# A change to a kernel

A Trainium2 kernel in raw Bass. Each change is traced through the code before it is run; then its result is given, and at the end why.

## The inputs

The reference program's inputs, by name, type and shape:

~~~text
x: float32 [8, 64, 256, 256]
L0_conv_mlp1_w: float32 [192, 64]
L0_conv_mlp1_b: float32 [192]
L0_conv_mlp2_w: float32 [64, 64]
L0_conv_mlp2_b: float32 [64]
L0_conv_sa1_w: float32 [64, 64]
L0_conv_sa2_w: float32 [128, 64]
L0_conv_bn_gamma: float32 [64]
L0_conv_bn_beta: float32 [64]
L1_conv_w1_real: float32 [64, 64, 32, 32]
L1_conv_w1_imag: float32 [64, 64, 32, 32]
L1_conv_w2_real: float32 [64, 64, 32, 32]
L1_conv_w2_imag: float32 [64, 64, 32, 32]
~~~

## The kernel

This version passes the check below. Parts that the changes do not touch are left out, as marked.

~~~python
from contextlib import ExitStack
import concourse.bass as bass
from concourse import mybir
import numpy as np
F32 = mybir.dt.float32
ACT = mybir.ActivationFunctionType
ALU = mybir.AluOpType
AX_X = mybir.AxisListType.X
P = 128
B, C, H, W = 8, 64, 256, 256
M1, M2 = 32, 32
NPIX = H * W
EPS = 1e-5
HALF = H // 2
NS = 4
DIRS = ((0, 1, 2, 3), (2, 3, 0, 1))
TR = 16
NT = H // TR
# ... lines 19 to 27 stand in the diff
CG = 8
NG = C // CG
OFF = {}
def constants():
    parts = []
    def put(name, a):
        a = np.asarray(a, np.float64)
        full = np.zeros((P, a.shape[1]))
        full[: a.shape[0]] = a
        OFF[name] = (sum(q.shape[1] for q in parts), a.shape[1])
        parts.append(full)
    p = np.arange(P)
    c = p % C
    put("ident", np.eye(P))
    put("group", 0.25 * (c[:, None] // 2 == c[None, :] // 2))
    put("chan", 0.5 * (c[:, None] == c[None, :]))
    put("halfones", np.full((P, P), 0.5))
    put("ones", np.ones((P, P)))
    dmask = np.zeros((P, NS))
    for branch in range(2):
        for q in range(4):
            dmask[branch * C + q * 16: branch * C + (q + 1) * 16, DIRS[branch][q]] = 1
# ... lines 50 to 55 stand in the diff
    row = np.arange(H)
    frow = np.zeros((P, 2, C))
    for par in range(2):
        k = np.arange(par, NM, 2)
        a = th * np.outer(np.arange(P), k)
        frow[:, par, :len(k)] = np.cos(a)
        frow[:, par, NP:NP + len(k)] = np.sin(a)
    put("frow", frow.reshape(P, -1))
    col = np.arange(W)
    a = 2 * np.pi / W * np.outer(col, np.arange(M2))
    cc, ss = np.cos(a), np.sin(a)
    fc = np.concatenate([cc, -ss, cc, -ss], 1)
    fs = np.concatenate([-ss, -cc, ss, cc], 1)
    fcol = np.stack([fc, fs], 1).reshape(2, P, 2, 4 * M2).transpose(1, 0, 2, 3)
    put("fcol", fcol.reshape(P, -1))
    kx = np.concatenate([np.arange(M1), np.arange(-M1, 0)])
    ar = th * np.outer(kx, row)
    put("irow", np.concatenate([np.cos(ar), -np.sin(ar)], 0))
    wt = np.where(np.arange(M2) == 0, 1.0, 2.0)[:, None] / NPIX
    ac = 2 * np.pi / W * np.outer(np.arange(M2), col)
    ih = np.concatenate([wt * np.cos(ac), -wt * np.sin(ac)], 0)
    put("icol", np.block([[ih, np.zeros_like(ih)], [np.zeros_like(ih), ih]]))
    return np.concatenate(parts, 1).astype(np.float32)
CONST = constants()
def program(nc, x, w1m, b1m, w2m, b2m, sa1, sa2, gamma, beta, wr1, wi1, wr2, wi2, const, out):
    top = ExitStack()
# ... lines 82 to 94 stand in the diff
            return psum[first:first + parts, n * 512:n * 512 + cols]
        def sb(ctx, name, shape):
            return ctx.enter_context(nc.sbuf_tensor(name, shape, F32))
        def table(ctx, names):
            t = sb(ctx, "tab_" + "_".join(names), [P, sum(OFF[n][1] for n in names)])
            at, got = 0, {}
            for n in names:
                o, k = OFF[n]
# ... lines 103 to 110 stand in the diff
        mrow = sb(top, "mrow", [1, B * C])
        ph = ExitStack()
        with ph:
            NX = 4
            XT = [sb(ph, f"stat_x{i}", [P, TR * W]) for i in range(NX)]
            stats = sb(ph, "stats", [P, NQ * NT * 8 * 6])
            raw = sb(ph, "raw", [P, NQ, 6])
            st = sb(ph, "st", [P, 6, B])
            ecol = sb(ph, "ecol", [P, NQ * NT * 2])
            erow = sb(ph, "erow", [P, NQ * 2])
            junk = sb(ph, "junk", [P, W])
            names = ["ident", "group", "chan", "halfones", "ones", "dmask", "spread", "npix"]
            T = table(ph, names)
            ident, group, chan, halfones, ones, dmask, spread, npix = (T[n][0] for n in names)
# ... lines 125 to 139 left out
            at = sb(ph, "at", [C, B])
# ... lines 141 to 147 left out
            s_x = [sem(f"stat_loaded{i}") for i in range(NX)]
            stat_dve, stat_act = sem("stat_dve_done"), sem("stat_act_done")
            edge_order = sem("edge_order")
            weights = sem("weights_loaded")
            with nc.Block() as block:
                @block.sync
                def _(sp):
                    with sp.Fori(0, NQ) as q:
                        for t in range(NT):
                            sp.wait_ge(stat_dve, q * NT + t + 1)
                            sp.wait_ge(stat_act, q * NT + t + 1)
# ... lines 159 to 162 left out
                def _(pool):
                    for n in names:
                        pool.dma_start(T[n][0], T[n][1]).then_inc(weights, 16)
                    for j in range(2):
                        pool.dma_start(w1d[:, j, :], w1m[0:P, :]).then_inc(weights, 16)
                        pool.dma_start(w2d[:, j, :], w2m).then_inc(weights, 16)
                        for n, v in enumerate((b2m, gamma, beta)):
                            pool.dma_start(vec[j * C:(j + 1) * C, n:n + 1],
                                           v.rearrange("(p a) -> p a", a=1)).then_inc(weights, 16)
                    pool.dma_start(sa1s[:, :], sa1).then_inc(weights, 16)
# ... lines 173 to 180 stand in the diff
                    act.sem_inc(stat_act, NX)
                    act.sem_inc(edge_order, 1)
                    with act.Fori(0, NQ) as b:
                        k = 0
                        for t in range(NT):
                            act.wait_ge(s_x[t % NX], b * (NT // NX * 16) + (t // NX + 1) * 16)
                            xt = XT[t % NX][:, :].rearrange("p (r w) -> p r w", w=W)
                            todo = [(xt[:, :, 0], ecol, b * (NT * 2) + t * 2, TR),
                                    (xt[:, :, W - 1], ecol, b * (NT * 2) + t * 2 + 1, TR)]
                            if t == 0:
                                todo.append((xt[:, 0, :], erow, b * 2, W))
                            if t == NT - 1:
                                todo.append((xt[:, TR - 1, :], erow, b * 2 + 1, W))
                            for src, dst, idx, width in todo:
                                act.wait_ge(edge_order, b * (NT * 2 + 2) + k + 1)
                                act.activation(junk[:, 0:width], src, ACT.Copy,
                                               accum_out=dst[:, bass.ds(idx, 1)]).then_inc(edge_order, 1)
                                k += 1
                            act.wait_ge(edge_order, b * (NT * 2 + 2) + k + 1)
                            act.sem_inc(stat_act, 1)
                @block.vector
                def _(dve):
                    dve.sem_inc(stat_dve, NX)
                    for b in range(NQ):
                        for t in range(NT):
                            dve.wait_ge(s_x[t % NX], b * (NT // NX * 16) + (t // NX + 1) * 16)
                            for q in range(8):
                                at = (b * NT + t) * 48 + q * 6
                                last = nc.vector.bn_stats(stats[:, at:at + 6], XT[t % NX][:, q * 512:(q + 1) * 512])
                            last.then_inc(stat_dve, 1)
                        dve.wait_ge(stat_dve, NX + (b + 1) * NT)
                        nc.vector.bn_aggr(raw[:, b, 0:2], stats[:, b * NT * 48:(b + 1) * NT * 48])
                    dve.wait_ge(edge_order, NQ * (NT * 2 + 2) + 1)
# ... lines 214 to 226 left out
            prep = sem("prep")
# ... lines 228 to 230 left out
            with nc.Block() as block:
                @block.tensor
                def _(pe):
# ... lines 234 to 236 left out
                    nc.tensor.transpose(bank(3, P, C), sa2s[:, :], ident).then_inc(prep, 1)
                    pe.wait_ge(prep, at_("spread"))
                    for d in range(2):
                        last = nc.tensor.matmul(bank(6 + d, NQ * 6), spread[:, d * P:(d + 1) * P],
                                                raw[:, :, :].rearrange("p b k -> p (b k)"), start=True, stop=True)
                    last.then_inc(prep, 1)
                    pe.wait_ge(prep, at_("group_mean"))
                    nc.tensor.matmul(bank(4, B), group, mean, start=True, stop=True).then_inc(prep, 1)
                    pe.wait_ge(prep, at_("group_var"))
                    nc.tensor.matmul(bank(5, B), group, sm[:, 3, :], start=True, stop=True).then_inc(prep, 1)
# ... lines 247 to 254 left out
                    for q in range(4):
# ... lines 256 to 261 left out
                        last = nc.tensor.matmul(o, npix[0:1, :], b1r[:, k], start=False, stop=True)
# ... lines 263 to 280 left out
                    for b in range(B):
                        last = nc.tensor.matmul(psum[:, b * 256:(b + 1) * 256],
# ... lines 283 to 297 left out
                def _(dve):
# ... lines 299 to 306 left out
                    for d in range(2):
                        last = v.tensor_copy(st[:, :, d::2],
# ... lines 309 to 357 left out
                    v.reciprocal(col[:, 7:8], psum[:, 3585:3586]).then_inc(prep, 1)
# ... lines 359 to 375 left out
                    v.tensor_copy(params[:, 0:B, 2], bank(4, B)).then_inc(prep, 1)
# ... lines 377 to 381 left out
                    for d, (edge, sg) in enumerate(((23, 1.0), (23, -1.0), (22, 1.0), (22, -1.0))):
                        last = v.scalar_tensor_tensor(out=td[:, d, :], in0=sm[:, edge, :], scalar=sg,
                                                      in1=sm[:, 31, :], op0=ALU.mult, op1=ALU.add)
                    last.then_inc(prep, 1)
                    dve.wait_ge(prep, at_("pool_copy"))
                    v.tensor_copy(asb[:, :], psum[0:B, 0:C]).then_inc(prep, 1)
# ... lines 388 to 397 left out
                    v.tensor_tensor(soft[:, 0, :], soft[:, 3, :], soft[:, 4, :], ALU.add).then_inc(prep, 1)
# ... lines 399 to 406 left out
                    v.tensor_scalar(sm[:, 13, :], bank(1, B), b1c[:, :], None, ALU.add).then_inc(prep, 1)
# ... lines 408 to 416 left out
                    v.tensor_scalar(sm[:, 15, :], bank(3, B), vec[:, 0:1], None, ALU.add).then_inc(prep, 1)
                    dve.wait_ge(prep, at_("cbr"))
                    v.tensor_tensor(params[:, 0:B, 3], sm[:, 15, :], r, ALU.mult).then_inc(prep, 1)
                    dve.wait_ge(prep, at_("rhs"))
                    for b in range(B):
                        last = v.tensor_tensor(rhs[:, b, :, :], w2s[:, b, :].unsqueeze(1).to_broadcast([P, NS, C]),
                                               mb[:, b, :].unsqueeze(2).to_broadcast([P, NS, C]), ALU.mult)
                    last.then_inc(prep, 1)
                    dve.wait_ge(prep, at_("wall"))
                    mats = psum[:, 0:B * 256].rearrange("p (b d o) -> p b d o", b=B, d=NS)
                    for b in range(B):
                        for half, slot, d in LAYOUT:
                            h = slice(half * C, (half + 1) * C)
                            v.tensor_scalar(wall[h, b, slot * C:(slot + 1) * C], mats[h, b, d, :],
                                            sm[h, 6, b:b + 1], None, ALU.mult)
# ... lines 432 to 462 stand in the diff
                body(ITER - 1, True)
            with nc.Block() as block:
                @block.sync
# ... lines 466 to 505 stand in the diff
                    pe.sem_inc(conv_done, NX)
                    with pe.Fori(0, ITER) as i:
                        for n in range(NI):
# ... lines 509 to 629 stand in the diff
                    pe.wait_ge(n2_tab, 32)
                    for b in range(B):
# ... lines 632 to 639 stand in the diff
                    nc.scalar.activation(sv[:, 7, :], sv[:, 6, :], ACT.Sqrt).then_inc(n2, 1)
# ... lines 641 to 659 stand in the diff
                    dve.wait_ge(n2, 8)
                    v.scalar_tensor_tensor(out=norm2[:, 1, :], in0=sv[:, 4, :], scalar=-float(NPIX),
                                           in1=norm2[:, 0, :], op0=ALU.mult, op1=ALU.mult)
        KEPT = 4
        x1_kept = [sb(top, f"x1_tile{i}", [P, 2, CG, W]) for i in range(KEPT)]
        ph = ExitStack()
        with ph:
            T = table(ph, ["ident", "frow", "fcol"])
            ident = T["ident"][0]
            frow = T["frow"][0].rearrange("p (a m) -> p a m", a=2)
            fcol = T["fcol"][0].rearrange("p (a k m) -> p a k m", a=2, k=2)
            NX, XW = KEPT, x1_kept
            ED = [[sb(ph, f"fwd_{n}{i}", [P, CG, W]) for n in ("sum", "diff")] for i in range(2)]
            RS = [sb(ph, f"fwd_rows{i}", [P, 512]) for i in range(2)]
# ... lines 674 to 676 left out
            tab, loaded = sem("fwd_tables"), [sem(f"fwd_loaded{i}") for i in range(NX)]
            sum_done, diff_done = sem("fwd_sum"), sem("fwd_diff")
            row_done, row_out, tr_done, tr_out = (sem("fwd_" + n) for n in ("row", "row_out", "tr", "tr_out"))
            col_done, col_act, col_dve = (sem("fwd_" + n) for n in ("col", "col_act", "col_dve"))
            cur, neg_done, modes_stored = (sem("fwd_" + n) for n in ("cur", "neg", "stored"))
# ... lines 682 to 689 left out
                return g // 4 if g % 4 == 2 and g // 4 < PARTS else None
            with nc.Block() as block:
                @block.sync
                def _(sp):
                    for n in ("ident", "frow", "fcol"):
                        sp.dma_start(*T[n]).then_inc(tab, 16)
                    with sp.Fori(0, B // 2) as i:
                        for G0 in range(2 * NG):
                            sp.wait_ge(sum_done, i * (2 * NG) + G0 + 1)
                            sp.wait_ge(diff_done, i * (2 * NG) + G0 + 1)
# ... lines 700 to 706 stand in the diff
                @block.tensor
                def _(pe):
                    pe.sem_inc(row_done, 8)
                    pe.sem_inc(tr_done, 2)
                    pe.wait_ge(tab, 48)
                    def rows(i, n):
                        G0, cp = n // 4, n % 4
                        if cp == 0:
                            pe.wait_ge(sum_done, i * (2 * NG) + G0 + NX + 1)
                            pe.wait_ge(diff_done, i * (2 * NG) + G0 + NX + 1)
                        pe.wait_ge(row_out, i * (2 * NR) + n + 1)
                        for par in range(2):
                            last = nc.tensor.matmul(bank(n % 2, 512, C, par * C), frow[:, par, :],
                                                    ED[G0 % 2][par][:, 2 * cp:2 * cp + 2, :],
                                                    start=True, stop=True)
                        last.then_inc(row_done, 1)
                    def transposes(i, n):
                        pe.wait_ge(row_out, i * (2 * NR) + 2 + n + 1)
                        pe.wait_ge(tr_out, i * (2 * NR) + n + 1)
                        for q in range(4):
                            at = (2 + n % 2) * 512 + q * P
                            last = nc.tensor.transpose(psum[:, at:at + P], RS[n % 2][:, q * P:(q + 1) * P], ident)
                        last.then_inc(tr_done, 1)
                    def columns(c, buf, m, first=False):
# ... lines 731 to 737 left out
                        for p in range(4 * m, min(4 * m + 4, 17)):
                            wide = 2 if p < 16 else 1
                            at = (4 + m % 4) * 512 + p % 4 * P
                            for q in range(4):
                                a, k = q // 2, q % 2
                                mode = k * 2 * NP + 2 * p
                                last = nc.tensor.matmul(
# ... lines 745 to 747 left out
                        last.then_inc(col_done, 1)
                    def body(i, first):
                        for j in range(2):
                            c, skip = i * 2 + j - 1, first and j == 0
                            one = first and j == 1
# ... lines 753 to 788 left out
                def _(act):
                    act.sem_inc(row_out, 2)
                    def copies(c, m, first=False):
# ... lines 792 to 796 left out
                        for par, slot, count, sign, pos in col_copies(m):
                            dst, src = col_views(m, par, slot, count, sign, pos)
                            last = nc.scalar.activation(dst, src, ACT.Copy, scale=ncur[par * C:(par + 1) * C, 0:1])
# ... lines 800 to 825 left out
                def _(dve):
# ... lines 827 to 833 left out
                    def take(c, cs):
                        nc.vector.tensor_copy(ncur[:, :], norm2[:, :, cs].rearrange("p a b -> p (a b)")).then_inc(cur, 1)
                        dve.wait_ge(cur, c + 1)
                    def copies(c, m, first=False):
# ... lines 838 to 840 left out
                        for par, slot, count, sign, pos in col_copies(m):
                            dst, src = col_views(m, par, slot, count, sign, pos)
                            last = nc.vector.tensor_scalar(dst, src, ncur[par * C:(par + 1) * C, 0:1], None, ALU.mult)
# ... lines 844 to 850 left out
                    def body(i, first):
                        sums_of(i, 0)
                        for j in range(2):
# ... lines 854 to 858 left out
                            for n in range(j * NR, (j + 1) * NR):
# ... lines 860 to 865 left out
                                for par in range(2):
                                    last = nc.vector.tensor_copy(dst[:, :, :, par::2],
# ... lines 868 to 890 left out
        ph = ExitStack()
        with ph:
# ... lines 893 to 895 left out
            loaded = [sem(f"mode_loaded{i}") for i in range(2)]
            stored = [sem(f"mode_stored{i}") for i in range(2)]
# ... lines 898 to 900 left out
            with nc.Block() as block:
# ... lines 902 to 913 left out
                def _(pe):
                    pe.sem_inc(mixed, 2)
                    pe.wait_ge(zero, 1)
                    for s in range(2):
                        with pe.Fori(0, 4) as i:
                            for j in range(2):
# ... lines 920 to 922 left out
                                for ky in range(M2):
                                    for k in range(4):
                                        kx = k if s == 0 else 3 - k
                                        at = j * 2048 + ky * C
                                        last = nc.tensor.matmul(psum[32 * k:32 * k + 2 * B, at:at + C],
# ... lines 928 to 931 left out
                def _(act):
# ... lines 933 to 935 left out
                    def imag(s, cw, j):
                        act.dma_start(WT[j][1:P:2, :, :], views[s][1][:, :, bass.ds(cw * P, P)]
                                      ).then_inc(loaded[j], 16)
                    imag(0, 0, 0)
                    imag(0, 1, 1)
                    def body(s, i, final):
                            for j in range(2):
# ... lines 943 to 947 left out
                                act.wait_ge(stored[j], i * 64 + 256 * s + 16)
                                nc.scalar.activation(YS[j][:, 0:1024], psum[:, j * 2048:j * 2048 + 1024],
                                                     ACT.Copy).then_inc(out_act, 1)
                                act.wait_ge(out_act, i * 2 + j + 8 * s + 3)
                                act.wait_ge(out_dve, i * 2 + j + 8 * s + 3)
                                for k in range(4):
                                    act.dma_start(yd[:, bass.ds((i * 2 + j) * 4 + 32 * s + k, 1), :, :]
                                                  .rearrange("q k m c -> q (k m c)"),
                                                  YS[j][32 * k:32 * k + 2 * B, :]).then_inc(stored[j], 16)
# ... lines 957 to 960 left out
                    for j in range(2):
                        act.wait_ge(stored[j], 8 * 64 + 16)
                @block.vector
                def _(dve):
                    dve.sem_inc(out_dve, 2)
                    nc.vector.memset(psum[:, :], 0.0).then_inc(zero, 1)
                    for s in range(2):
                        with dve.Fori(0, 4) as i:
                            for j in range(2):
                                dve.wait_ge(mixed, i * 2 + j + 8 * s + 3)
                                dve.wait_ge(stored[j], i * 64 + 256 * s + 16)
                                nc.vector.tensor_copy(YS[j][:, 1024:2048], psum[:, j * 2048 + 1024:j * 2048 + 2048]
                                                      ).then_inc(out_dve, 1)
        ph = ExitStack()
        with ph:
            T = table(ph, ["irow", "icol", "sign"])
# ... lines 977 to 982 left out
            TS = [sb(ph, f"inv_t{i}", [P, W]) for i in range(2)]
            tab, y_loaded = sem("inv_tables"), sem("inv_y_loaded")
            loaded = [sem(f"inv_loaded{i}") for i in range(NX)]
            stored = [sem(f"inv_stored{i}") for i in range(NX)]
            x_free = sem("inv_x_free")
            y_mean, y_ready, row_done, row_out, col_done, added = (
                sem("inv_" + n) for n in ("y_mean", "y", "row", "row_out", "col", "added"))
            NR = C // 2
            def batch(i, j):
                return B - 1 - j - i * 2 if isinstance(i, int) else i * -2 + (B - 1 - j)
            def group_at(n):
                return (n + KEPT) % NG * CG
            with nc.Block() as block:
                @block.sync
                def _(sp):
                    for n in ("irow", "icol", "sign"):
                        sp.dma_start(*T[n]).then_inc(tab, 16)
                    def body(i, first):
                        for j in range(2):
                            sp.wait_ge(y_ready, i * 2 + j + 1)
                            for n, dst in enumerate((YA, YB)):
                                for half in range(2):
                                    q = half if n == 0 else 1 - half
                                    sp.dma_start(dst[half * C:(half + 1) * C, :, :],
                                                 yd[bass.ds(batch(i, j) * 2 + q, 1), :, :, :]
                                                 .rearrange("q k m c -> (q k) m c")).then_inc(y_loaded, 16)
                            for g in range(NG):
                                G0 = j * NG + g
                                if first and G0 < KEPT:
                                    sp.sem_inc(loaded[g], 32)
                                    continue
                                sp.wait_ge(x_free, i * (2 * NG) + G0 + 1)
# ... lines 1015 to 1021 stand in the diff
                    with sp.Fori(1, B // 2) as i:
                        body(i, False)
                @block.tensor
                def _(pe):
                    pe.sem_inc(row_done, 2 * NR)
                    pe.sem_inc(col_done, 2)
                    pe.wait_ge(tab, 48)
                    with pe.Fori(0, B // 2) as i:
                        def rows(n):
                            j, o = n // NR, group_at(n % NR // 4) + n % 4 * 2
# ... lines 1032 to 1037 left out
                        def cols(n):
                            pe.wait_ge(row_out, i * (2 * NR) + 2 + n + 1)
                            pe.wait_ge(added, i * (2 * NR) + n + 1)
                            for a in range(2):
                                last = nc.tensor.matmul(bank(n % 2 * 2 + a), TS[n % 2][:, a * P:(a + 1) * P], icol,
                                                        start=True, stop=True)
                            last.then_inc(col_done, 1)
# ... lines 1045 to 1050 left out
                def _(act):
                    act.sem_inc(row_out, 2)
                    act.sem_inc(y_ready, 1)
                    act.wait_ge(tab, 48)
                    with act.Fori(0, B // 2) as i:
                        for j in range(2):
# ... lines 1057 to 1061 left out
                            for n in range(j * NR, (j + 1) * NR):
                                act.wait_ge(row_done, i * (2 * NR) + 2 * NR + n + 1)
                                act.wait_ge(col_done, i * (2 * NR) + n + 1)
                                nc.scalar.activation(TS[n % 2][:, :], bank(6 + n % 2, W), ACT.Copy).then_inc(row_out, 1)
                @block.vector
                def _(dve):
                    dve.sem_inc(added, 2)
                    with dve.Fori(0, B // 2) as i:
                        for n in range(2 * NR):
                            if n in (0, NR - 2):
                                j = int(n > 0)
                                dve.wait_ge(y_loaded, (i * 2 + j) * 64 + 64)
                                nc.vector.tensor_tensor(YA[0:1, 0, :], YA[0:1, 0, :],
                                                        mrow[:, bass.ds(batch(i, j) * C, C)],
                                                        ALU.add).then_inc(y_mean, 1)
                            G0, cp = n // 4, n % 4
                            xw = XW[G0 % NX][:, :, 2 * cp:2 * cp + 2, :].rearrange("p a c w -> p a (c w)")
                            if cp == 0:
                                dve.wait_ge(loaded[G0 % NX], i * (2 * NG // NX * 32) + G0 // NX * 32 + 32)
                            dve.wait_ge(col_done, i * (2 * NR) + 2 + n + 1)
                            nc.vector.tensor_tensor(xw, xw, psum[:, n % 2 * 1024:n % 2 * 1024 + 1024]
                                                    .rearrange("p (a k) -> p a k", a=2), ALU.add).then_inc(added, 1)
                @block.gpsimd
                def _(pool):
                    pool.sem_inc(x_free, NX)
                    with pool.Fori(0, B // 2) as i:
                        for G0 in range(2 * NG + 1):
                            if G0 < 2 * NG:
                                pool.wait_ge(added, i * (2 * NR) + 2 + 4 * (G0 + 1))
                                for a in range(2):
                                    pool.dma_start(out_rows[a * P:(a + 1) * P,
                                                            bass.ds(batch(i, G0 // NG) * C + group_at(G0), CG), :],
                                                   XW[G0 % NX][:, a, :, :]).then_inc(stored[G0 % NX], 16)
                            if G0 >= 1:
                                G1 = G0 - 1
                                pool.wait_ge(stored[G1 % NX], i * (2 * NG // NX * 32) + (G1 // NX + 1) * 32)
# ... lines 1098 to 1112 left out
        args.append(nc.dram_tensor(name, a.shape, F32, kind="ExternalInput").ap())
# ... lines 1114 to 1119 left out
~~~

## The check

Each version is built for the chip and then run in the instruction-level simulator with its race detector on. The run must end, and the outputs must be finite and agree with the reference within bounds. A version can fail by a data race, a semaphore race, a deadlock, NaN or inf, wrong values, a read of memory that it has not written, or a refusal by the build. The simulator fills memory that was never written with NaN and refuses most reads of bytes that still belong to an earlier tile. The race detector takes semaphore waits and drains, with what follows from them, as order. Queue order serves between TensorE's matmuls and transposes, except in the row-tile case below; on another engine it does not order a compute instruction's write after an earlier compute instruction's read, whatever the distance. It also counts as data races, when nothing orders them, two engines on one PSUM bank and 32-partition quadrant, reads included; two matmuls from different row tiles of one tiling mode into one bank and quadrant; and two Pool instructions in which different Q7 cores both read or both write the same 16 partitions, the cores being counted from each operand's start partition. A wait on an engine's compute instruction covers its earlier compute instructions. Most reads of SBUF or PSUM bytes last written under another tensor's name are refused, padding included.

## Change 1, to the kernel above

~~~diff
--- before.py
+++ after.py
@@ -19,9 +19,8 @@
 NQ = B // 2
 SP_ = 8
 SC = SP_ * W
-MR = 2 * SP_
 LAYOUT = ((0, 0, 2), (1, 0, 1), (0, 1, 0), (1, 1, 3))
-PITCH = W + 1
+PITCH = W + 2
 NM = M1 + 1
 NP = (NM + 1) // 2
 KX = 2 * M1
@@ -50,6 +49,8 @@
     put("dmask", dmask)
     spread = np.stack([1.0 * (p[:, None] == d * C + c[None, :]) for d in range(2)], 1)
     put("spread", spread.reshape(P, -1))
+    both = np.stack([0.5 * ((p[:, None] // C == d) & (c[:, None] // 2 == c[None, :] // 2)) for d in range(2)], 1)
+    put("both", both.reshape(P, -1))
     put("sign", np.stack([np.where(p < C, 1.0, -1.0)] * 2, 1))
     put("npix", np.full((1, B), float(NPIX)))
     th = 2 * np.pi / H
@@ -82,13 +83,13 @@
     with top:
         def sem(name):
             return top.enter_context(nc.semaphore(name))
-        x1 = nc.dram_tensor("x1_scratch", (B, H, C, W), F32, kind="Internal").ap()
+        x1 = nc.dram_tensor("x1_scratch", (NQ, H, 2, C, W), F32, kind="Internal").ap()
         xd = nc.dram_tensor("modes_in", (P, B, 2, KX, M2), F32, kind="Internal").ap()
         yd = nc.dram_tensor("modes_out", (2 * B, KX, M2, C), F32, kind="Internal").ap()
         xd_part = xd.rearrange("(c a) b r k m -> a c b r k m", a=2)
         x_bc = x.rearrange("b c h w -> (b c) (h w)")
         x_rows = x.rearrange("b c h w -> (b c) h w")
-        x1_rows = x1.rearrange("b h c w -> h b (c w)")
+        x1_rows = x1.rearrange("q h e c w -> h q e (c w)")
         out_rows = out.rearrange("b c h w -> h (b c) w")
         psum = top.enter_context(nc.psum_tensor("psum", [P, 4096], F32))
         def bank(n, cols=512, parts=P, first=0):
@@ -103,8 +104,8 @@
                 got[n] = (t[:, at:at + k], const[:, o:o + k])
                 at += k
             return got
-        params = sb(top, "params", [P, B + 1, 4])
-        wall = sb(top, "wall", [P, B + 1, P])
+        params = sb(top, "params", [P, B, 4])
+        wall = sb(top, "wall", [P, B, P])
         sums = sb(top, "sums", [P, B * NT])
         sqs = sb(top, "sqs", [P, B * NT])
         norm2 = sb(top, "norm2", [P, 2, B])
@@ -173,8 +174,6 @@
                     pool.dma_start(sa2s[:, :], sa2).then_inc(weights, 16)
                     pool.dma_start(b1c[:, :], b1m[0:P].rearrange("(p a) -> p a", a=1)).then_inc(weights, 16)
                     pool.dma_start(b1r[:, :], b1m[0:P].rearrange("(a p) -> a p", a=1)).then_inc(weights, 16)
-                    pool.memset(wall[:, B, :], 0.0)
-                    pool.memset(params[:, B, :], 0.0)
                     pool.wait_ge(weights, 16 * (len(names) + 14))
                 @block.scalar
                 def _(act):
@@ -432,31 +431,33 @@
         ph = ExitStack()
         with ph:
             NX = 4
-            XT = [sb(ph, f"mix_x{i}", [P, MR + 1, PITCH]) for i in range(NX)]
+            OWN = SP_ + 2
+            TAPS = SP_ + 1
+            U = [sb(ph, f"mix_u{i}", [P, OWN * PITCH]) for i in range(NX)]
+            V = [sb(ph, f"mix_v{i}", [P, TAPS * PITCH]) for i in range(NX)]
             XC = [sb(ph, f"centred{i}", [P, SC]) for i in range(NX)]
             G = [sb(ph, f"gated{i}", [P, SC]) for i in range(NX)]
-            XO = [sb(ph, f"mix_out{i}", [P, SC]) for i in range(2)]
-            SQ = sb(ph, "square", [P, SC])
-            one = sb(ph, "one", [P, MR + 1])
-            wcur = [sb(ph, f"wcur{i}", [P, P]) for i in range(2)]
+            one = sb(ph, "one", [P, OWN, 2])
+            wcur = [sb(ph, f"wcur{i}", [P, 2, P]) for i in range(2)]
             pcur = [sb(ph, f"pcur{i}", [P, 6]) for i in range(2)]
             loaded = [sem(f"mix_loaded{i}") for i in range(NX)]
-            stored = [sem(f"mix_stored{i}") for i in range(2)]
-            one_set = sem("mix_one_set")
-            doubled, padded, batch_ready = sem("mix_doubled"), sem("mix_padded"), sem("mix_batch_ready")
+            stored = [sem(f"mix_stored{i}") for i in range(NX)]
+            one_set, batch_ready = sem("mix_one_set"), sem("mix_batch_ready")
+            padded, low_done, up_done, doubled = (sem("mix_" + n) for n in ("padded", "v_low", "v_up", "doubled"))
             xc_done, sig_done, conv_done, sq_done = (sem("mix_" + n) for n in ("xc", "sig", "conv", "sq"))
-            h_done, o_done, xc_dve = sem("mix_h"), sem("mix_o"), sem("mix_xc_dve")
-            NB = H // MR
+            h_done, o_done = sem("mix_h"), sem("mix_o")
+            NB = H // SP_
             NI = 2 * NB
-            ITER = B // 2
-            x1_par = x1.rearrange("b (r e) c w -> b (e c) r w", e=2)
-            def split(n):
-                return n % 2 == 1
+            ITER = NQ // 2
+            SHIFT = PITCH + 1
+            x1_out = x1.rearrange("q h e c w -> q (e c) h w")
+            def rows_of(t):
+                return t[:, :].rearrange("p (r w) -> p r w", w=PITCH)
             def loaded_by(i, n):
                 q, t = n % NX, n % NB
                 edge = 16 if q in (0, NX - 1) else 0
-                batch = NB // NX * 32 + edge
-                return i * (2 * batch) + n // NB * batch + (t // NX + 1) * 32 + (edge if q == 0 or t == NB - 1 else 0)
+                pair = NB // NX * 16 + edge
+                return i * (2 * pair) + n // NB * pair + (t // NX + 1) * 16 + (edge if q == 0 or t == NB - 1 else 0)
             def iterations(engine, body):
                 with engine.Fori(0, ITER - 1) as i:
                     body(i, False)
@@ -466,40 +467,45 @@
                 def _(sp):
                     with sp.Fori(0, ITER) as i:
                         for n in range(NI):
-                            ch = bass.ds((i * 2 + n // NB) * C, C)
-                            t, xt = n % NB, XT[n % NX]
+                            pair, u = bass.ds((i * 2 + n // NB) * P, P), rows_of(U[n % NX])
+                            t = n % NB
                             sp.wait_ge(conv_done, i * NI + n + 1)
-                            sp.wait_ge(sig_done, i * NI + n + 1)
-                            r0 = t * MR - 1
-                            lo = max(r0, 0)
-                            sp.dma_start(xt[0:C, lo - r0:MR // 2 + 1, 1:W + 1],
-                                         x_rows[ch, lo:r0 + MR // 2 + 1, :]).then_inc(loaded[n % NX], 16)
-                            hi = min(r0 + MR + 2, H)
-                            sp.dma_start(xt[C:P, MR // 2:hi - r0 - 1, 0:W],
-                                         x_rows[ch, r0 + 1 + MR // 2:hi, :]).then_inc(loaded[n % NX], 16)
+                            r0 = t * SP_ - 1
+                            lo, hi = max(r0, 0), min(r0 + OWN, H)
+                            sp.dma_start(u[:, lo - r0:hi - r0, 1:W + 1],
+                                         x_rows[pair, lo:hi, :]).then_inc(loaded[n % NX], 16)
                             if t == 0:
-                                sp.dma_start(xt[0:C, 0:1, 1:W + 1], x_rows[ch, 0:1, :]).then_inc(loaded[n % NX], 16)
+                                sp.dma_start(u[:, 0:1, 1:W + 1], x_rows[pair, 0:1, :]).then_inc(loaded[n % NX], 16)
                             if t == NB - 1:
-                                sp.dma_start(xt[C:P, MR:MR + 1, 0:W], x_rows[ch, H - 1:H, :]
+                                sp.dma_start(u[:, OWN - 1:OWN, 1:W + 1], x_rows[pair, H - 1:H, :]
                                              ).then_inc(loaded[n % NX], 16)
-                    for k in range(2):
-                        sp.wait_ge(stored[k], B * NB // 2 * 16 + 16)
+                    for k in range(NX):
+                        sp.wait_ge(stored[k], ITER * NI // NX * 16 + 16)
                 @block.gpsimd
                 def _(pool):
-                    nc.gpsimd.memset(one[:, :], 1.0).then_inc(one_set, 1)
+                    nc.gpsimd.memset(one[:, :, :], 1.0).then_inc(one_set, 1)
                     pool.wait_ge(one_set, 1)
-                    def pad(i, n):
-                        pool.wait_ge(doubled, i * NI + n + 1)
-                        for half, to, of in ((0, 0, 1), (1, W, W - 1)):
-                            h = slice(half * C, (half + 1) * C)
-                            last = nc.gpsimd.tensor_tensor(XT[n % NX][h, :, to], XT[n % NX][h, :, of],
-                                                           one[h, :], ALU.mult)
-                        last.then_inc(padded, 1)
-                    pad(0, 0)
-                    pad(0, 1)
+                    def pad(i, n, up_before):
+                        pool.wait_ge(loaded[n % NX], loaded_by(i, n))
+                        pool.wait_ge(up_done, up_before)
+                        u = rows_of(U[n % NX])
+                        nc.gpsimd.tensor_tensor(u[:, :, 0:W + 2:W + 1], u[:, :, 1:W + 1:W - 1], one[:, :, :],
+                                                ALU.mult).then_inc(padded, 1)
+                    def up(i, n):
+                        pool.wait_ge(padded, i * NI + n + 1)
+                        pool.wait_ge(conv_done, i * NI + n + 1)
+                        k = TAPS * PITCH - 1
+                        nc.gpsimd.tensor_copy(V[n % NX][C:P, 0:k], U[n % NX][C:P, SHIFT:SHIFT + k]).then_inc(up_done, 1)
+                    for n in range(3):
+                        pad(0, n, n)
+                        up(0, n)
+                    pad(0, 3, 3)
                     def body(i, final):
-                        for n in range(NI - 2 * final):
-                            pad(i, n + 2)
+                        for n in range(NI):
+                            if not (final and n + 3 >= NI):
+                                up(i, n + 3)
+                            if not (final and n + 4 >= NI):
+                                pad(i, n + 4, i * NI + n + 4)
                     iterations(pool, body)
                 @block.tensor
                 def _(pe):
@@ -509,121 +515,117 @@
                             j, k = n // NB, n % 2
                             if n % NB == 0:
                                 pe.wait_ge(batch_ready, i * 2 + j + 1)
-                            pe.wait_ge(padded, i * NI + n + 1)
+                            pe.wait_ge(doubled, i * NI + n + 1)
                             pe.wait_ge(h_done, i * NI + n + 1)
+                            taps = (rows_of(U[n % NX]), rows_of(V[n % NX]))
                             for m in range(2):
                                 for q in range(4):
-                                    for par in range(2):
-                                        r0 = 1 - m + par + q * 4
-                                        last = nc.tensor.matmul(bank(k * 4 + q, 512, C, par * C),
-                                                                wcur[j][:, m * C:(m + 1) * C],
-                                                                XT[n % NX][:, r0:r0 + 3:2, m:m + W],
+                                    for e in range(2):
+                                        r0 = 1 - m + q * 2
+                                        last = nc.tensor.matmul(bank(k * 4 + q, 512, C, e * C),
+                                                                wcur[j][:, e, m * C:(m + 1) * C],
+                                                                taps[e][:, r0:r0 + 2, m:m + W],
                                                                 start=(m == 0), stop=(m == 1))
                             last.then_inc(conv_done, 1)
                 @block.scalar
                 def _(act):
-                    act.sem_inc(sq_done, 2)
-                    act.sem_inc(sig_done, NX)
-                    for k in range(2):
+                    act.sem_inc(sq_done, NX)
+                    for k in range(NX):
                         act.sem_inc(stored[k], 16)
+                    def low(i, n):
+                        act.wait_ge(padded, i * NI + n + 1)
+                        act.wait_ge(conv_done, i * NI + n + 1)
+                        k = TAPS * PITCH
+                        nc.scalar.activation(V[n % NX][0:C, 0:k], U[n % NX][C:P, 0:k], ACT.Copy).then_inc(low_done, 1)
                     def gate(i, n):
                         j = n // NB % 2
                         if n % NB == 0:
                             act.wait_ge(batch_ready, i * 2 + n // NB + 1)
-                        act.wait_ge(padded, i * NI + n + 1)
-                        act.wait_ge(o_done, i * NI + n + 1)
-                        for half in range(1 if split(n) else 2):
-                            h = slice(half * C, (half + 1) * C)
-                            last = nc.scalar.activation(
-                                XC[n % NX][h, :].rearrange("p (r w) -> p r w", w=W),
-                                XT[n % NX][h, 1:MR:2, 1 - half:1 - half + W],
-                                ACT.Identity, bias=pcur[j][h, 4:5])
-                        last.then_inc(xc_done, 1)
                         act.wait_ge(xc_done, i * NI + n + 1)
-                        if split(n):
-                            act.wait_ge(xc_dve, i * NB + n // 2 + 1)
+                        act.wait_ge(sq_done, i * NI + n + 1)
+                        act.wait_ge(stored[n % NX], i * (NI // NX * 16) + n // NX * 16 + 16)
                         nc.scalar.activation(G[n % NX][:, :], XC[n % NX][:, :], ACT.Sigmoid,
                                              bias=pcur[j][:, 1:2], scale=pcur[j][:, 0:1]).then_inc(sig_done, 1)
-                    gate(0, 0)
-                    gate(0, 1)
+                    for n in range(2):
+                        low(0, n)
+                        gate(0, n)
                     def body(i, final):
                         for n in range(NI):
-                            j, k, y0 = n // NB, n % 2, n % NB * SP_
                             if not (final and n + 2 >= NI):
+                                low(i, n + 2)
                                 gate(i, n + 2)
-                            act.wait_ge(o_done, i * NI + NX + n + 1)
-                            act.dma_start(x1_par[bass.ds(i * 2 + j, 1), :, y0:y0 + SP_, :]
+                            act.wait_ge(o_done, i * NI + n + 1)
+                            y0 = n % NB * SP_
+                            act.dma_start(x1_out[bass.ds(i * 2 + n // NB, 1), :, y0:y0 + SP_, :]
                                           .rearrange("b p r w -> (b p) r w"),
-                                          XO[k][:, :].rearrange("p (r w) -> p r w", w=W)).then_inc(stored[k], 16)
-                            act.wait_ge(sq_done, i * NI + n + 2)
-                            nc.scalar.activation(SQ[:, :], XO[k][:, :], ACT.Square,
+                                          G[n % NX][:, :].rearrange("p (r w) -> p r w", w=W)).then_inc(stored[n % NX], 16)
+                            nc.scalar.activation(XC[n % NX][:, :], G[n % NX][:, :], ACT.Square,
                                                  accum_out=sqs[:, bass.ds(i * NI + n, 1)]).then_inc(sq_done, 1)
                     iterations(act, body)
                 @block.vector
                 def _(dve):
-                    def take(b, j):
-                        nc.vector.tensor_copy(wcur[j][:, :], wall[:, bass.ds(b, 1), :].rearrange("p a k -> p (a k)"))
-                        nc.vector.tensor_copy(pcur[j][:, 0:4], params[:, bass.ds(b, 1), :].rearrange("p a k -> p (a k)"))
-                        nc.vector.tensor_scalar(pcur[j][:, 4:5],
-                                                params[:, bass.ds(b, 1), 2:3].rearrange("p a k -> p (a k)"),
-                                                -1.0, None, ALU.mult).then_inc(batch_ready, 1)
-                    def up(i, n):
-                        dve.wait_ge(loaded[n % NX], loaded_by(i, n))
-                        xt, h = XT[n % NX], MR // 2
-                        nc.vector.tensor_copy(xt[C:P, 0:h, 0:W], xt[0:C, 1:h + 1, 1:W + 1])
-                    def down(n):
-                        xt, h = XT[n % NX], MR // 2
-                        nc.vector.tensor_copy(xt[0:C, h + 1:MR + 1, 1:W + 1], xt[C:P, h:MR, 0:W]).then_inc(doubled, 1)
+                    def take(q, j):
+                        for e in range(2):
+                            h = slice(e * C, (e + 1) * C)
+                            nc.vector.tensor_copy(wcur[j][:, e, :],
+                                                  wall[:, bass.ds(q * 2 + e, 1), :].rearrange("p a k -> p (a k)"))
+                            nc.vector.tensor_copy(pcur[j][h, 0:4],
+                                                  params[h, bass.ds(q * 2 + e, 1), :].rearrange("p a k -> p (a k)"))
+                            last = nc.vector.tensor_scalar(pcur[j][h, 4:5],
+                                                           params[h, bass.ds(q * 2 + e, 1), 2:3]
+                                                           .rearrange("p a k -> p (a k)"), -1.0, None, ALU.mult)
+                        last.then_inc(batch_ready, 1)
                     def centre(i, n):
                         j = n // NB % 2
-                        dve.wait_ge(doubled, i * NI + n + 1)
-                        nc.vector.tensor_scalar(XC[n % NX][C:P, :].rearrange("p (r w) -> p r w", w=W),
-                                                XT[n % NX][C:P, 1:MR:2, 0:W],
-                                                pcur[j][C:P, 4:5], None, ALU.add).then_inc(xc_dve, 1)
+                        dve.wait_ge(loaded[n % NX], loaded_by(i, n))
+                        dve.wait_ge(sq_done, i * NI + n + 1)
+                        nc.vector.tensor_scalar(XC[n % NX][:, :].rearrange("p (r w) -> p r w", w=W),
+                                                rows_of(U[n % NX])[:, 1:SP_ + 1, 1:W + 1],
+                                                pcur[j][:, 4:5], None, ALU.add).then_inc(xc_done, 1)
+                    def double(i, n):
+                        dve.wait_ge(xc_done, i * NI + n + 1)
+                        dve.wait_ge(low_done, i * NI + n + 1)
+                        dve.wait_ge(up_done, i * NI + n + 1)
+                        k = TAPS * PITCH - 1
+                        nc.vector.tensor_copy(U[n % NX][C:P, 0:k], U[n % NX][0:C, SHIFT:SHIFT + k]).then_inc(doubled, 1)
                     dve.sem_inc(h_done, 2)
-                    dve.sem_inc(o_done, NX)
                     take(0, 0)
                     dve.wait_ge(batch_ready, 1)
                     for n in range(2):
-                        up(0, n)
-                        down(n)
-                    centre(0, 1)
+                        centre(0, n)
+                        double(0, n)
                     def body(i, final):
                         for n in range(NI):
                             j, k = n // NB, n % 2
                             ahead = not (final and n + 2 >= NI)
                             if ahead:
-                                up(i, n + 2)
+                                centre(i, n + 2)
                             dve.wait_ge(conv_done, i * NI + NX + n + 1)
-                            dve.wait_ge(sig_done, i * NI + NX + n + 1)
+                            dve.wait_ge(sig_done, i * NI + n + 1)
                             nc.vector.scalar_tensor_tensor(out=G[n % NX][:, :], in0=psum[:, k * SC:(k + 1) * SC],
                                                            scalar=pcur[j][:, 3:4], in1=G[n % NX][:, :],
                                                            op0=ALU.add, op1=ALU.mult).then_inc(h_done, 1)
                             if ahead:
-                                down(n + 2)
+                                double(i, n + 2)
                             dve.wait_ge(h_done, i * NI + 2 + n + 1)
-                            dve.wait_ge(stored[k], i * (NB * 16) + n // 2 * 16 + 16)
-                            dve.wait_ge(sq_done, i * NI + n + 1)
-                            nc.vector.scalar_tensor_tensor(out=XO[k][:, :], in0=G[n % NX][:, :],
+                            nc.vector.scalar_tensor_tensor(out=G[n % NX][:, :], in0=G[n % NX][:, :],
                                                            scalar=1.0, in1=XC[n % NX][:, :],
                                                            op0=ALU.add, op1=ALU.mult,
                                                            accum_out=sums[:, bass.ds(i * NI + n, 1)]
                                                            ).then_inc(o_done, 1)
-                            if ahead and split(n + 2):
-                                centre(i, n + 2)
-                            if n % NB == NB // 2:
+                            if n % NB == NB // 2 and not (final and j == 1):
                                 take(i * 2 + j + 1, 1 - j)
                                 dve.wait_ge(batch_ready, i * 2 + j + 2)
                     iterations(dve, body)
         ph = ExitStack()
         with ph:
-            T = table(ph, ["group", "ident"])
+            T = table(ph, ["both", "ident"])
             sv = sb(ph, "norm2_values", [P, 10, B])
             n2_tab, n2 = sem("norm2_table"), sem("norm2_steps")
             with nc.Block() as block:
                 @block.sync
                 def _(sp):
-                    for n in ("group", "ident"):
+                    for n in ("both", "ident"):
                         sp.dma_start(*T[n]).then_inc(n2_tab, 16)
                 @block.tensor
                 def _(pe):
@@ -632,8 +634,10 @@
                         nc.tensor.matmul(psum[0:1, 512 + b * C:512 + (b + 1) * C], params[0:C, b, 2:3],
                                          T["ident"][0][0:C, 0:C], start=True, stop=True)
                     pe.wait_ge(n2, 2)
-                    nc.tensor.matmul(bank(0, 2 * B), T["group"][0], sv[:, 2:4, :].rearrange("p a b -> p (a b)"),
-                                     start=True, stop=True).then_inc(n2, 1)
+                    for d in range(2):
+                        last = nc.tensor.matmul(psum[:, d * 1024:d * 1024 + 2 * NQ], T["both"][0][:, d * P:(d + 1) * P],
+                                                sv[:, 2, :], start=True, stop=True)
+                    last.then_inc(n2, 1)
                 @block.scalar
                 def _(act):
                     act.wait_ge(n2, 6)
@@ -641,19 +645,20 @@
                 @block.vector
                 def _(dve):
                     v = nc.vector
-                    inv = 1.0 / (HALF * W)
-                    v.reduce_sum(sv[:, 0, :], sums[:, :].rearrange("p (b n) -> p b n", b=B), axis=AX_X)
-                    v.reduce_sum(sv[:, 1, :], sqs[:, :].rearrange("p (b n) -> p b n", b=B), axis=AX_X).then_inc(n2, 1)
+                    inv = 1.0 / NPIX
+                    v.reduce_sum(sv[:, 0, 0:NQ], sums[:, :].rearrange("p (q n) -> p q n", q=NQ), axis=AX_X)
+                    v.reduce_sum(sv[:, 0, NQ:B], sqs[:, :].rearrange("p (q n) -> p q n", q=NQ), axis=AX_X).then_inc(n2, 1)
                     dve.wait_ge(n2, 1)
-                    v.tensor_scalar(sv[:, 2, :], sv[:, 0, :], inv, None, ALU.mult)
-                    v.tensor_scalar(sv[:, 3, :], sv[:, 1, :], inv, None, ALU.mult).then_inc(n2, 1)
+                    v.tensor_scalar(sv[:, 2, :], sv[:, 0, :], inv, None, ALU.mult).then_inc(n2, 1)
                     dve.wait_ge(n2, 3)
-                    v.tensor_copy(sv[:, 4, :], bank(0, B))
+                    for d in range(2):
+                        v.tensor_copy(sv[:, 4, d::2], psum[:, d * 1024:d * 1024 + NQ])
+                        v.tensor_copy(sv[:, 8, d::2], psum[:, d * 1024 + NQ:d * 1024 + 2 * NQ])
                     v.tensor_scalar(mrow[:, :], bank(1, B * C, 1), float(NPIX), None, ALU.mult).then_inc(n2, 1)
                     dve.wait_ge(n2, 4)
                     v.tensor_tensor(sv[:, 5, :], sv[:, 4, :], sv[:, 4, :], ALU.mult).then_inc(n2, 1)
                     dve.wait_ge(n2, 5)
-                    v.scalar_tensor_tensor(out=sv[:, 6, :], in0=bank(0, 2 * B)[:, B:], scalar=EPS, in1=sv[:, 5, :],
+                    v.scalar_tensor_tensor(out=sv[:, 6, :], in0=sv[:, 8, :], scalar=EPS, in1=sv[:, 5, :],
                                            op0=ALU.add, op1=ALU.subtract).then_inc(n2, 1)
                     dve.wait_ge(n2, 7)
                     v.reciprocal(norm2[:, 0, :], sv[:, 7, :]).then_inc(n2, 1)
@@ -700,7 +705,7 @@
                             for a in range(2):
                                 g = G0 % NG * CG
                                 sp.dma_start(XW[G0 % NX][:, a, :, :].rearrange("p c w -> p (c w)"),
-                                             x1_rows[a * P:(a + 1) * P, bass.ds(i * 2 + G0 // NG, 1), g * W:(g + CG) * W]
+                                             x1_rows[a * P:(a + 1) * P, bass.ds(i, 1), G0 // NG, g * W:(g + CG) * W]
                                              .rearrange("p b k -> p (b k)")).then_inc(loaded[G0 % NX], 16)
                 def loaded_by(i, G0):
                     return i * (2 * NG // NX * 32) + (G0 // NX + 1) * 32
@@ -1015,7 +1020,7 @@
                                 for a in range(2):
                                     c0, a = group_at(g), 1 - a
                                     sp.dma_start(XW[g % NX][:, a, :, :].rearrange("p c w -> p (c w)"),
-                                                 x1_rows[a * P:(a + 1) * P, bass.ds(batch(i, j), 1),
+                                                 x1_rows[a * P:(a + 1) * P, bass.ds(i * -1 + (NQ - 1), 1), 1 - j,
                                                          c0 * W:(c0 + CG) * W].rearrange("p b k -> p (b k)")
                                                  ).then_inc(loaded[g % NX], 16)
                     body(0, True)
~~~

### Trace

1. The hunks in order.
- Constants: `MR` goes, `PITCH` becomes 258, table `both` is added.
- DRAM: `x1` becomes (NQ, H, 2, C, W), with `x1_rows` to match.
- `params` and `wall` lose row B, and so do the two Pool memsets.
- Mix phase: buffers U, V, XC, G (4 each), `one` [P,10,2], `wcur` [P,2,P]; semaphores padded, v_low, v_up, doubled, xc, sig, conv, sq, h, o, stored[4].
- Mix engines: new load, pad, up, low, gate, centre, double, conv and store.
- norm2: pair statistics through `both`, on banks 0 and 2.
- Forward and inverse loads index `x1_rows` by pair and half.

2. Space of the mix phase per partition. U: 10·258·4 = 10320, four make 41280. V: 9·258·4 = 9288, four make 37152. XC and G: 8192 each, eight make 65536. `one` 80, `wcur` 2048, `pcur` 48. Sum 146144. Top: `params` 128, `wall` 4096, `sums` and `sqs` 4·16·... = B·NT·4 = 256 each, NT = 128/16 = 8, `norm2` 64, `mrow` 2048: about 6.9 KB. The total is near 153 KB against about 208 KiB, so it fits.

3. Counts. NB = 256/8 = 32, NI = 64, ITER = 2. `sums` has B·NT = 64 columns, while `accum_out=sums[:, bass.ds(i * NI + n, 1)]` reaches 1·64+63 = 127. Is `sums` too short? NT is `H // 2 // TR`, where line 17 reads `NT = H // TR` = 256/16 = 16. So NT is 16, the columns are 128, and index 127 fits. This corrects the 256 bytes of step 2 to 512 each. Before, NB = 16 gave NI 32 over 4 trips, also 128. norm2 splits 128 as q = 4 by 32, and pair i·2+n//32 owns columns 32·pair onward: it agrees.

4. Loads. `loaded_by`: q=0, edge 16, pair = 8·16+16 = 144. Slot 0 receives tiles 0,4,..,28, eight loads and one edge at t=0: 144. n=0 waits 16+16 = 32; n=32 waits 144+32. Slot 3: t=31 gives 128+16. Slots 1 and 2: 128. All agree. Two DMAs share a semaphore in one slot, but each wait is the whole total, so it cannot be met early. Are successive fills of one slot ordered? The load waits `conv_done >= i*NI+n+1` with NX primed: n=4 needs 5, so conv 0 is done, which came after pad, low, up, centre and double of tile 0. Row 0 for t=0 is written from row 0 (lo−r0 = 1 for the main load, so row 0 is free for the edge); t=31: r0 = 247, hi = 256, rows 0..8, and row 9 from H−1. The edge DMA overlaps nothing.

5. Pad. Pool writes columns 0 and 257 (`0:W+2:W+1` = 0, 257) from columns 1 and 256 (`1:W+1:W-1` = 1, 256). Shapes [P,10,2]. Every operand starts at partition 0, so core shares match. `one_set` is waited on. Does the pad of tile n+4 overwrite columns that an unfinished reader needs? It waits `loaded`, which implies conv of n is done. `up_done` of n+4 counts also follows. The centre reads columns 1..256 only, in rows 1..8: disjoint from the pad's writes.

6. Up. Pool copies U[C:P, 259:259+2321] to V[C:P, 0:2321]. U has 2580 columns, 259+2321 = 2580: in bounds. TAPS·PITCH = 2322. Waits: `padded >= n+1`, `conv_done >= n+1`, which means conv n−4 done with V. Prologue: pad 0..2 with up 0..2, then pad 3. `pad(0,1,1)` waits `up_done>=1`, fine. In the body: up(n+3) needs padded n+4 (done by pad n+3), then pad(n+4) waits up_done = n+4. At body n=0, up(3), pad(4) needs loaded for tile 4, which needs conv 0. At n=63 in trip 0, up(66): n%4 = 2, the `i*NI+66` counts hold; `loaded_by(0,66)`: t=2, 66//32·128+16 fits slot 2. For pad(64+k) slot 0: 2·144+32, right. Is each Pool pair of instructions two reads of the same partitions by different cores? Up starts at 64: a core count from 64 puts core 0 on partitions 64..79, while pad counts core 4 there. Pad n+4 touches U[(n+4)%4] and waits up_done for n+3, completing all earlier Pool work. Up waits `padded` n+1, but in the body the preceding pad is exactly that one. So consecutive Pool instructions are always separated by completion waits.

7. Low. ScalarE: V[0:C, 0:2322] from U[C:P, 0:2322], on partitions 64 to 0. Semantics: V low = second batch, unshifted; V high = second batch, shifted by one row and column (259). Double: U[C:P] gets U[0:C] shifted. So U = batch e=0 with shift, V = batch e=1 with shift. Double writes U[C:P, 0:2321], which low and up read; it waits `low_done` and `up_done`. It also needs centre's read of U[C:P]: `xc_done >= n+1`. Pad finished before low. DVE input at quadrant 0 and output at quadrant 2 has one input only.

8. Does the tap read unwritten bytes? taps rows r0:r0+2 with r0 = 1−m+2q. m=0: rows 1..8, columns 0..255; m=1: rows 0..7, columns 1..256. The high half at (r,c) holds source (r+1,c+1): m=0 gives rows 2..9, columns 1..256, m=1 rows 1..8, columns 2..257. The low half: rows 1..8 columns 0..255, rows 0..7 columns 1..256. The low lot covers (dy,dx) = (0,−1),(−1,0); the high lot (+1,0),(0,+1). LAYOUT (0,0,2),(1,0,1),(0,1,0),(1,1,3) assigns half 0 slot 0, half 1 slot 0, half 0 slot 1, half 1 slot 1. In the old form the high half at column c held x column c, row +1, and read slot 0 column 0..: x column c, row+1; slot 1: column 1.., row 0: the same four taps. The last element read at high: row 8, column 255 = 8·258+255 = 2319 < 2321. V row 8 fits in 9 rows.

9. Matmul order. The moving operand [P,2,256] is 512 columns. Outputs for e=0 at partitions 0..63 and e=1 at 64..127: start on e and m at the same bank are in different quadrants, so `start` for e=1 clears only its own. Both have K = 128, so no row tiles. conv waits `doubled`, whose wait chain holds low, up and centre. Psum k·4 banks with `h_done>=n+1` primed 2: conv n follows h n−2. Sound.

10. XC and G. centre(n+2) writes XC[(n+2)%4] after `sq_done >= n+3`, primed 4: square n−2 done, which was also XC's last writer and followed o n−2 through `o_done`. Gate n+2 waits `xc_done`, `sq_done >= n+3` and `stored[(n+2)%4]`: base 16 plus 16 per earlier use, (n+2)//4·16+16. NI//NX·16 = 256 per trip, right. G's previous readers, square and the store, are covered. Square writes XC while the o op read it: `o_done`; gate's read of XC by ScalarE itself precedes: o follows h follows `sig_done`. h writes G in place after sig; o writes G in place after `h_done >= n+3` (primed 2). The store and square then read G after `o_done >= n+1`, unprimed now.

11. Deadlock. DVE body n: centre(n+2) needs square n−2, issued in ACT body n−2 after o n−2: available. ACT body n: low(n+2) needs padded n+3 and conv n−2; gate(n+2) needs centre n+2, square n−2, store n−2. DVE conv n needs double n, done in body n−2. double(n+2) needs low and up n+2; up n+2 is issued in Pool body n−1, before pad n+3, which waits on load n+3 and so conv n−1. No cycle. Prologue: double(0,0) waits low 0, up 0; centre 1 is next; ACT low 1 follows gate 0, which waits on centre 0. Clear.

12. take(q,j). At n%32 == 16, trip i, j: take(i·2+j+1, 1−j). wcur[1−j]'s readers are conv up to the previous pair: the last, tile n−17, is waited by DVE. pcur[1−j] readers on ScalarE: gates up to tile n−17, with sig waited. Is gate n−17+... of the older pair on ACT finished? sig_done up to n covers it. Writers: gate(n+2) at n=30 needs `batch_ready >= i*2+2`, given at 16. `not (final and j==1)` keeps the index to pair 3. For pair i·2+2 in trip 0: q·2+e = 5, within 8. `wall` and `params` are written in prep, all 128 partitions of `params` assumed from the use `params[:, 0:B, 2]`. The `pcur` tensor_scalar and copies carry column 4 from `params` directly, so no same-engine dependency. Is `pcur[:,3:4]` read by DVE ordered? `dve.wait_ge(batch_ready, ...)` closes it. Do `params` entries hold the same batch in both halves, [C:P, batch]? `params[:, 0:B, 2]` from `bank(4, B)` with `group` comparing c over both halves: duplicated values. Column 3 comes from `bank(3, B)` with `vec[:, 0:1]` filled in both halves. Columns 0 and 1 stand in lines left out.

13. norm2. sv[:,0,0:4] sums, 4:8 sqs; scaled into sv[:,2,:]. `both` carries 0.5 over a two-channel group, batch d: mean over 2 channels, 1/NPIX. Matmul output at 0 and 1024 (banks 0 and 2), 8 columns; bank 1 holds the row at 512. DVE reads at `n2>=3`: steps 1, 2, 3 keep the count. `sv[:,4,d::2]` gets batch 2q+d. Then `sv[:,8,:]` is read after `n2>=4`. sv has 10 rows. The mean matmul into bank 1, partition 0, with `n2_tab` 32 waited, precedes in PE order.

14. DRAM views. x1_out "q (e c) h w" from (q,h,e,c,w): e and c adjacent, stride C·W then W, mergeable. Tile write [128, 8, 256] matches. Forward: `x1_rows[..., ds(i,1), G0//NG, ...]` gives batch 2i+half. Inverse batch(i,j) = 7−j−2i = 2(3−i)+(1−j): index `i*-1+3`, half 1−j. Agrees; `i` is a loop value, as `i * -2 +` already was in `batch`, and body(0) is skipped for the kept tiles or uses plain 3. The rearrange "p b k" on three dims after the integer index holds.

15. Removed Pool memsets: their neighbours keep `pool.wait_ge(weights, ...)`, and no printed read of row B remains. The `group` name stays in the first table.

16. Weighing: the riskiest access is `double` overwriting U[C:P] read by low, up and centre, closed by its three waits. The second is the in-place G write by o, closed by `h_done`. DVE in-place G and the ACT store are closed by `o_done`, and the reuse of the slot by `stored`. No fault is found on the printed lines; the remaining risk lies in omitted lines and in builder limits, so a pass is forecast.

Verdict before the run: it passes the check (chance of passing: 77 in 100).

### Result

The version passed the check. It also gave the right result on a Trainium2 chip.

## Why change 1 passed

A near version failed with a data race:

~~~text
RaceCondition: Serialization hazard (Pool instruction with Q7 core 0 reading SBUF partitions 64-79 then Pool instruction with Q7 core 4 reading SBUF partitions 64-79): the earlier instruction is Pool instruction #30 and engine Pool is only synchronized with Pool instructions through #29 when the current instruction issues; two Q7 cores both reading, or both writing, the same 16 SBUF partitions at the same time can corrupt data and hang the Pool engine (seen on trn2 hardware). Make the Pool engine wait for the earlier instruction's completion before it issues the current one.
Earlier instruction:
[cut]
~~~

From that version to this one:

~~~diff
--- before.py
+++ after.py
@@ -486,6 +486,7 @@
                     nc.gpsimd.memset(one[:, :, :], 1.0).then_inc(one_set, 1)
                     pool.wait_ge(one_set, 1)
-                    def pad(i, n):
+                    def pad(i, n, up_before):
                         pool.wait_ge(loaded[n % NX], loaded_by(i, n))
+                        pool.wait_ge(up_done, up_before)
                         u = rows_of(U[n % NX])
                         nc.gpsimd.tensor_tensor(u[:, :, 0:W + 2:W + 1], u[:, :, 1:W + 1:W - 1], one[:, :, :],
@@ -497,7 +498,7 @@
                         nc.gpsimd.tensor_copy(V[n % NX][C:P, 0:k], U[n % NX][C:P, SHIFT:SHIFT + k]).then_inc(up_done, 1)
                     for n in range(3):
-                        pad(0, n)
+                        pad(0, n, n)
                         up(0, n)
-                    pad(0, 3)
+                    pad(0, 3, 3)
                     def body(i, final):
                         for n in range(NI):
@@ -505,5 +506,5 @@
                                 up(i, n + 3)
                             if not (final and n + 4 >= NI):
-                                pad(i, n + 4)
+                                pad(i, n + 4, i * NI + n + 4)
                     iterations(pool, body)
                 @block.tensor
~~~

The easiest place to break is the Pool queue. `up` reads `U[n % NX][C:P, ...]`, which starts at partition 64, so core 0 reads partitions 64-79. `pad` reads U from partition 0, so there core 4 reads 64-79. The rule is given by the check and the message: two Pool instructions in which different cores both read the same 16 partitions need a completion wait or an explicit drain between them. The Trainium skill's GPSIMD page agrees that consecutive Pool instructions are no barrier between cores.

From `up` to the next `pad`, `pool.wait_ge(up_done, up_before)` is that wait. In the body `pad(i, n + 4, i * NI + n + 4)` follows `up(i, n + 3)`. `up_done` is not primed, so that count needs copies 0 to n+3 complete. In the prologue `pad(0, 1, 1)` waits for copy 0. From `pad` to `up`, `padded` at `i * NI + n + 1` already covers the latest pad, in both versions.

The near version lacks only the `up_done` wait. Its `loaded` wait for tile n+4 reaches back through conv n to copy n, not copy n+3. The message puts core 0 first and core 4 second, with Pool synchronized only through #29, so the pair is an `up` followed by a `pad`; likely the first such pair, since tile numbers are not named. The changed version passed the check and gave the right result on the chip; the near version on a chip: not run.

The trace in hindsight. The forecast was right. Step 6 decided it: "Up starts at 64: a core count from 64 puts core 0 on partitions 64..79, while pad counts core 4 there", closed by both waits.

False: step 2, "NT = 128/16 = 8" and "256 each". H is 256, so NT is 16 and `sums` and `sqs` take 512 bytes each; step 3 corrects this. Step 3 first says "`sums` has B·NT = 64 columns"; it has 128, as the step then finds. Its "line 17 reads `NT = H // TR`" should be line 18.

Step 12 assumed that `params` fills all 128 partitions, and columns 0 and 1 are written in left-out lines. The pass settles that doubt for the checked values, and the builder-limit doubt of step 16.

To carry over. When a change puts Pool instructions with different start partitions next to each other, count the Q7 cores from each operand's start and find a completion wait or an explicit drain in each direction, even when both only read the shared partitions.
